# Keep-warm matmuls around the last batch's attention output projections on TensorE

A Trainium2 kernel in raw Bass, reviewed for correctness before it was run.

## The reference

~~~python
import numpy as np
import jax
import jax.numpy as jnp
def _softmax(x, axis=-1):
    return jax.nn.softmax(x, axis=axis)
def _gelu(x):
    return jax.nn.gelu(x, approximate=True)
def _silu(x):
    return jax.nn.silu(x)
def _sigmoid(x):
    return jax.nn.sigmoid(x)
def _layernorm(x, axis=-1, eps=1e-05):
    m = jnp.mean(x, axis=axis, keepdims=True)
    v = jnp.var(x, axis=axis, keepdims=True)
    return (x - m) / jnp.sqrt(v + eps)
def _scatter_add(tgt, idx, src, axis=0):
    return tgt.at[idx].add(src)
def _segment_sum(src, seg, n):
    return jax.ops.segment_sum(src, seg, n)
kernel_name = 'mk_decoder_postln_d1_seqx_r8_675d49'
def setup_inputs(seed: int=0):
    np.random.seed(seed)
    _w = jnp.asarray
    def _rec_inputs():
        import jax
        import jax.numpy as jnp
        _rk = jax.random.key(seed)
        x = -0.000125 + 0.9999 * jax.random.normal(jax.random.fold_in(_rk, 1), (4, 256, 256), jnp.float32)
        _lenS = 256 - jax.random.randint(jax.random.fold_in(_rk, 7), (4,), 0, max(1, 256 // 4) + 1, jnp.int32)
        _lenS2 = 256 - jax.random.randint(jax.random.fold_in(_rk, 8), (4,), 0, max(1, 256 // 4) + 1, jnp.int32)
        itok_BxS_13_99985 = jax.random.randint(jax.random.fold_in(_rk, 11), (4, 256), 13, 99986, jnp.int32)
        _ctx_2048P = jax.random.normal(jax.random.fold_in(_rk, 12), (4, 16, 256), jnp.float32)
        _ctx_2048c = jax.random.dirichlet(jax.random.fold_in(_rk, 512), 0.3 * jnp.ones((16,), jnp.float32), (4, 256))
        _ctx_2048t = jnp.einsum('bsk,bkd->bsd', _ctx_2048c, _ctx_2048P)
        _ctx_2048t = _ctx_2048t * jax.lax.rsqrt(jnp.mean(jnp.square(_ctx_2048t)) + 1e-12) * 0.953939
        ctx_2048 = 6.82029e-06 + 0.0200006 * (_ctx_2048t + 0.3 * jax.random.normal(jax.random.fold_in(_rk, 612), (4, 256, 256), jnp.float32))
        return (x, itok_BxS_13_99985, ctx_2048)
    x, itok_BxS_13_99985, ctx_2048 = _rec_inputs()
    def _L0_attn_setup():
        import math
        import jax, jax.numpy as jnp
        import numpy as np
        D_MODEL = 256
        NUM_HEADS = 16
        key = jax.random.key(seed)
        k1, k2, k3, k4, k5 = jax.random.split(key, 5)
        s = 1.0 / math.sqrt(D_MODEL)
        return {'in_features': jax.random.normal(k1, (2, 256, D_MODEL), dtype=jnp.float32), 'q_proj': jax.random.normal(k2, (D_MODEL, D_MODEL), dtype=jnp.float32) * s, 'k_proj': jax.random.normal(k3, (D_MODEL, D_MODEL), dtype=jnp.float32) * s, 'v_proj': jax.random.normal(k4, (D_MODEL, D_MODEL), dtype=jnp.float32) * s, 'o_proj': jax.random.normal(k5, (D_MODEL, D_MODEL), dtype=jnp.float32) * s}
    _L0_attn_all = _L0_attn_setup()
    _L0_attn_in = {k: v for k, v in _L0_attn_all.items() if k in ('q_proj', 'k_proj', 'v_proj', 'o_proj')}
    del _L0_attn_all
    def _L0_xattn_setup():
        import jax, jax.numpy as jnp
        import numpy as np
        B, S, D = (4, 512, 256)
        E = 4
        F = 1024 // E
        VOCAB = 12500
        key = jax.random.key(seed)
        k1, k2, k3, k4, k5 = jax.random.split(key, 5)
        hidden_states = jax.random.normal(k1, (B, S, D), dtype=jnp.float32)
        token_ids = jax.random.randint(k2, (B, S), 0, VOCAB, dtype=jnp.int64)
        Wg = jax.random.normal(k3, (E, F, D), dtype=jnp.float32) * 0.02
        Wu = jax.random.normal(k4, (E, F, D), dtype=jnp.float32) * 0.02
        Wd = jax.random.normal(k5, (E, D, F), dtype=jnp.float32) * 0.02
        return {'hidden_states': hidden_states, 'token_ids': token_ids, 'Wg': Wg, 'Wu': Wu, 'Wd': Wd}
    _L0_xattn_all = _L0_xattn_setup()
    _L0_xattn_in = {k: v for k, v in _L0_xattn_all.items() if k in ()}
    del _L0_xattn_all
    def _L0_ffn_setup():
        import jax, jax.numpy as jnp
        import numpy as np
        D_MODEL = 256
        D_FF = 1024
        N_EXPERTS = 4
        B, S = (2, 256)
        key = jax.random.key(seed)
        ks = jax.random.split(key, 6)
        scale = 0.02
        return {'hidden_states': jax.random.normal(ks[0], (B, S, D_MODEL), dtype=jnp.float32), 'Wr': jax.random.normal(ks[1], (D_MODEL, N_EXPERTS), dtype=jnp.float32) * scale, 'br': jnp.zeros((N_EXPERTS,), dtype=jnp.float32), 'Wg': jax.random.normal(ks[2], (N_EXPERTS, D_MODEL, D_FF), dtype=jnp.float32) * scale, 'Wu': jax.random.normal(ks[3], (N_EXPERTS, D_MODEL, D_FF), dtype=jnp.float32) * scale, 'Wd': jax.random.normal(ks[4], (N_EXPERTS, D_FF, D_MODEL), dtype=jnp.float32) * scale}
    _L0_ffn_all = _L0_ffn_setup()
    _L0_ffn_in = {k: v for k, v in _L0_ffn_all.items() if k in ('Wr', 'br', 'Wg', 'Wu', 'Wd')}
    del _L0_ffn_all
    return {'x': x, 'itok_BxS_13_99985': itok_BxS_13_99985, 'ctx_2048': ctx_2048, 'L0_attn_q_proj': _L0_attn_in['q_proj'], 'L0_attn_k_proj': _L0_attn_in['k_proj'], 'L0_attn_v_proj': _L0_attn_in['v_proj'], 'L0_attn_o_proj': _L0_attn_in['o_proj'], 'L0_ffn_Wr': _L0_ffn_in['Wr'], 'L0_ffn_br': _L0_ffn_in['br'], 'L0_ffn_Wg': _L0_ffn_in['Wg'], 'L0_ffn_Wu': _L0_ffn_in['Wu'], 'L0_ffn_Wd': _L0_ffn_in['Wd']}
def reference(x, itok_BxS_13_99985, ctx_2048, L0_attn_q_proj, L0_attn_k_proj, L0_attn_v_proj, L0_attn_o_proj, L0_ffn_Wr, L0_ffn_br, L0_ffn_Wg, L0_ffn_Wu, L0_ffn_Wd):
    import jax
    import jax.numpy as jnp
    def _L0_attn_ref(in_features, q_proj, k_proj, v_proj, o_proj):
        import math
        import jax, jax.numpy as jnp
        import numpy as np
        D_MODEL = 256
        NUM_HEADS = 16
        B, S, D = in_features.shape
        H = NUM_HEADS
        d_k = D // H
        def proj(W):
            return (in_features @ W.T).reshape(B, S, H, d_k).transpose(0, 2, 1, 3)
        Q, K, V = (proj(q_proj), proj(k_proj), proj(v_proj))
        scores = jnp.einsum('bhqd,bhkd->bhqk', Q, K) / math.sqrt(d_k)
        causal = jnp.triu(jnp.ones((S, S), dtype=bool), k=1)
        scores = jnp.where(causal, -jnp.inf, scores)
        attn = jax.nn.softmax(scores, axis=-1)
        out = jnp.einsum('bhqk,bhkd->bhqd', attn, V)
        out = out.transpose(0, 2, 1, 3).reshape(B, S, D)
        return out @ o_proj.T
    def _L0_xattn_ref(hidden_states, token_ids, Wg, Wu, Wd):
        import jax, jax.numpy as jnp
        import numpy as np
        B, S, D = (4, 512, 256)
        E = 4
        F = 1024 // E
        VOCAB = 12500
        tokens_per_expert = VOCAB // E
        tid = jnp.clip(token_ids, 0, VOCAB - 1)
        expert_ids = jnp.minimum(tid // tokens_per_expert, E - 1)
        out = jnp.zeros_like(hidden_states)
        for e in range(E):
            g = jax.nn.silu(jnp.einsum('bsd,fd->bsf', hidden_states, Wg[e]))
            u = jnp.einsum('bsd,fd->bsf', hidden_states, Wu[e])
            y = jnp.einsum('bsf,df->bsd', g * u, Wd[e])
            out = jnp.where((expert_ids == e)[..., None], y, out)
        return out
    def _L0_ffn_ref(hidden_states, Wr, br, Wg, Wu, Wd):
        import jax, jax.numpy as jnp
        import numpy as np
        D_MODEL = 256
        D_FF = 1024
        N_EXPERTS = 4
        B, S = (2, 256)
        b, s, d = hidden_states.shape
        x = hidden_states.reshape(-1, d)
        logits = x @ Wr + br
        probs = jax.nn.softmax(logits, axis=-1)
        top_w, top_idx = jax.lax.top_k(probs, 1)
        g = jnp.einsum('td,edf->tef', x, Wg)
        u = jnp.einsum('td,edf->tef', x, Wu)
        h = jax.nn.silu(g) * u
        y = jnp.einsum('tef,efd->ted', h, Wd)
        sel = jnp.take_along_axis(y, top_idx[:, :, None], axis=1)[:, 0]
        out = sel * top_w
        return out.reshape(b, s, d)
    x = _layernorm(x + _L0_attn_ref(x, L0_attn_q_proj, L0_attn_k_proj, L0_attn_v_proj, L0_attn_o_proj), axis=-1)
    x = _layernorm(x + _L0_xattn_ref(x, itok_BxS_13_99985, ctx_2048, ctx_2048, ctx_2048), axis=-1)
    x = _layernorm(x + _L0_ffn_ref(x, L0_ffn_Wr, L0_ffn_br, L0_ffn_Wg, L0_ffn_Wu, L0_ffn_Wd), axis=-1)
    return x
_drawn_inputs = setup_inputs
def setup_inputs(seed=0):
    import zlib
    import numpy as np
    out = dict(_drawn_inputs(seed))
    spreads = {'L0_ffn_br': (0.0, 0.8)}
    factors = {'L0_ffn_Wr': 5.642, 'L0_ffn_Wg': 4.766, 'L0_ffn_Wu': 4.685, 'L0_ffn_Wd': 4.697}
    for name, (base, spread) in spreads.items():
        noise = np.random.default_rng([zlib.crc32(name.encode()), seed]).standard_normal(out[name].shape)
        drawn = base * np.exp(spread * noise) if base else spread * noise
        out[name] = jnp.asarray(drawn.astype(out[name].dtype))
    for name, factor in factors.items():
        out[name] = (out[name] * factor).astype(out[name].dtype)
    return out
~~~

## The kernel before

This version passed the check below.

Parts that the change does not touch are left out, as marked.

~~~python
from contextlib import ExitStack
import numpy as np
import concourse.bass as bass
import concourse.mybir as mybir
F32, F16, BF16, I32, U8 = (mybir.dt.float32, mybir.dt.float16, mybir.dt.bfloat16, mybir.dt.int32,
                          mybir.dt.uint8)
ALU, ACT, AX = mybir.AluOpType, mybir.ActivationFunctionType, mybir.AxisListType
P = 128
B, S, D = 4, 256, 256
H, DK = 16, 16
E, F = 4, 1024
T = B * S
NT = T // P
TB = S // P
NK = D // P
NF = F // P
NS = NT + E - 1
NA = NT - TB
NSA = NA + E - 1
DENSE_AT = (3, 6)
assert NSA + TB == NS and len(DENSE_AT) == TB
G = 4
NG = H // G
PAIRS = H // 2
STEPS = B * NG
AHEAD = NG + 1
EARLY = STEPS - AHEAD - 2
SLOT = 64
LAST_T, LAST_O = (7, 6), (4, 5)
HEAD = 32
RINGO = 6
VW = DK + 1
VROW = H * VW + HEAD - VW + 1
ROW = D + 2
VOCAB_PART = 12500 // E
W_SCALE = 256.0
EPS = 1e-5
NEG = -3.0e38
PAD_TOKEN = 4096.0
NOWHERE = 8192.0
LOGIT_LAG = 6
PARTS = ((0, 6), (6, NS))
PART_BANK = (6, 7)
AHEAD3 = 3
NR3 = (E - 1) * T + NS * P
CH = 1024
NCTX = E * NK * D // CH
EW = 2 * NK * F + NF * D
NCH = NCTX + E * EW // CH
RING = 4
LATE = 7
WINDOW = 3
WARM_START, WARM_GAP = 30, 8
DOWN = 2 * NK * F
def build(nc, x_tok, xT, ids, wqkvT, woT, ctxT, Wr, br, Wf, out):
    ctx = ExitStack()
    with ctx:
        def sb(name, shape, dt):
            return ctx.enter_context(nc.sbuf_tensor(name, shape, dt))
        def sem(name):
            return ctx.enter_context(nc.semaphore(name))
        wf_hi8 = sb("wf_hi", [P, 2 * E * EW], U8)
        wf_lo8 = sb("wf_lo", [P, 2 * E * EW], U8)
        wf_hi, wf_lo = wf_hi8[:, :].bitcast(F16), wf_lo8[:, :].bitcast(F16)
        ring = sb("ring", [P, RING * CH], F32)
        xT_hi = sb("xT_hi", [P, NK * T], F16)
# ... lines 67 to 116 left out
        ARENA = 73504
# ... lines 118 to 140 left out
        QT = [QT0, QT1, wf_hi[:, tail:tail + H * S].rearrange("p (h t) -> p h t", h=H)]
        KT = [KT0, KT1, wf_hi[:, tail + H * S:].rearrange("p (h t) -> p h t", h=PAIRS)]
        Vs = carve([NT, VROW], F32)
        Pf = [carve([3, G * P], F32) for _ in range(2)]
        OS = [carve([S], F32) for _ in range(RINGO)]
# ... lines 146 to 155 left out
        XS = carve([NS, ROW], F32)
# ... lines 157 to 183 left out
        ps = ctx.enter_context(nc.psum_tensor("ps", [P, 8, 512], F32))
        def ps16(k, rows=slice(0, P)):
            return ps[rows, k, :].bitcast(F16)
        sorted2 = nc.dram_tensor("sorted2", [NSA * P, ROW], F32, kind="Internal").ap()
        sorted3 = nc.dram_tensor("sorted3", [NR3, ROW], F32, kind="Internal").ap()
# ... lines 189 to 199 left out
        s_rdy, maxed, mT_done, m_row = (sem(n) for n in (
            "s_rdy", "maxed", "mT_done", "m_row"))
        st_rdy, exped, av_rdy, o_sb, oS_rdy, o_norm = (sem(n) for n in (
            "st_rdy", "exped", "av_rdy", "o_sb", "oS_rdy", "o_norm"))
        oT_rdy, oT_hi, oT_lo, wo_rdy, res1, bn1, mv1, rs1, x1_rdy = (sem(n) for n in (
            "oT_rdy", "oT_hi", "oT_lo", "wo_rdy", "res1", "bn1", "mv1", "rs1", "x1_rdy"))
# ... lines 206 to 240 left out
        def chunk_dst(c, hi):
            if c < NCTX:
                return (ctx_hi if hi else ctx_lo)[:, c * CH:(c + 1) * CH]
            c -= NCTX
            return (wf_hi if hi else wf_lo)[:, c * CH:(c + 1) * CH]
        def chunk_src(c):
            return ring[:, (c % RING) * CH:(c % RING + 1) * CH]
# ... lines 248 to 252 left out
        ATT_LO = (0, 1, 1, 1, 1, 0, 1, 1, 1, 0, 1, 1, 0, 2, 0, 0)
        ATT_CHUNKS = sum(ATT_LO)
        RING_CHUNKS = NCH - LATE
        EC = EW // CH
        GU = 2 * NK * F // CH
        BETWEEN = 2 * TB
        ENDING = ((2,), (1, 1), (1, 1), (1, 1))
        assert len(ATT_LO) == STEPS and ATT_CHUNKS + BETWEEN + WINDOW + sum(map(sum, ENDING)) == NCH
        assert NCH - sum(map(sum, ENDING)) <= RING_CHUNKS < NCH - sum(map(sum, ENDING)) + RING
        CTX_AT = 8
        ORDER = [NCTX + e * EC + c for e in range(E) for c in range(GU)]
        ORDER = ORDER[:CTX_AT] + list(range(NCTX)) + ORDER[CTX_AT:]
        GATES = len(ORDER)
# ... lines 266 to 284 left out
        def _(sp):
# ... lines 286 to 324 left out
            n = used = 0
            for step in range(STEPS):
                if step % NG == NG - 2 and step + NG + 2 < STEPS:
                    max_rows(step // NG + 1)
                elif step == EARLY:
# ... lines 330 to 467 left out
        def _(act):
# ... lines 469 to 519 left out
            def o_copy(n):
                act.wait_ge(av_rdy, n + 1)
                if n >= RINGO:
                    act.wait_ge(oS_rdy, TB * ((n - RINGO) // NG + 1))
                a.activation(OS[n % RINGO], ps[:, 6, 0:S], ACT.Copy).then_inc(o_sb, 1)
            def o_hi(b):
                act.wait_ge(oT_rdy, b + 1)
# ... lines 527 to 543 left out
            n = 0
            for step in range(STEPS):
                b, g = divmod(step, NG)
                if step >= 2:
# ... lines 548 to 569 left out
                if b == 1 and g == 1:
                    o_hi(b - 1)
            o_copy(STEPS - 2)
            o_copy(STEPS - 1)
            for j in range(TB):
                act.wait_ge(oT_last, j + 1)
# ... lines 576 to 680 left out
        def _(dve):
# ... lines 682 to 896 left out
            n = 0
            for step in range(STEPS):
                b, g = divmod(step, NG)
                if step + AHEAD < STEPS and step != EARLY + 1:
                    if 1 <= b < B - 1 and g == 1:
                        maxima(*divmod(step + AHEAD, NG), between=lambda: outputs(b - 1, 0))
# ... lines 903 to 1112 left out
        def _(pe):
# ... lines 1114 to 1119 left out
            def three(dst, x_h, x_l, w_h, w_l, nk):
# ... lines 1121 to 1123 left out
                return last
            def keep_warm(n, moving, bank=6):
                for _ in range(n):
                    t.matmul(ps[:, bank, 0:moving.shape[-1]], ones[:, :], moving, start=True, stop=True)
# ... lines 1128 to 1148 left out
                      lambda k: wqkv_lo[:, k, 2 * D:3 * D], NK).then_inc(proj_v, 1)
            def stack_T(tt):
                j = tt % 2
                pe.wait_ge(qkv_lo, 2 * tt + 2)
                pe.wait_ge(qkv_hi, 3 * tt + 3)
                for a in range(PAIRS):
                    last = t.transpose(ps16(bank_kT(tt))[:, a * P:(a + 1) * P],
                                       Ks[j][:, 2 * a:2 * a + 2].rearrange("p h s c -> p (h s c)"), identH[:, :])
                last.then_inc(kT_rdy, 1)
                for a in range(PAIRS):
                    last = t.transpose(ps16(bank_qT(tt))[:, a * P:(a + 1) * P],
                                       Qs[j][:, 2 * a:2 * a + 2].rearrange("p h s c -> p (h s c)"), identH[:, :])
                last.then_inc(qT_rdy, 1)
            def scores(b, g):
                n = NG * b + g
                q, k = QT[b % 3], KT[b % 3]
                step = n - AHEAD
                if step == -1:
                    pe.wait_ge(qkv_lo, 2 * 2 * TB + 2)
                elif step >= 1:
                    if stacked_at(step - 1) is not None:
                        pe.wait_ge(kT_done, stacked_at(step - 1) + 1)
                    elif projected_at(step - 1) is not None:
                        pe.wait_ge(qkv_lo, 2 * projected_at(step - 1) + 2)
                if g == 0:
                    pe.wait_ge(kT_done, TB * (b + 1))
                    pe.wait_ge(q_even, TB * (b + 1))
                    pe.wait_ge(q_odd, TB * (b + 1))
                    if b >= 3:
                        pe.wait_ge(row_z, 1)
                if n >= 1:
                    pe.wait_ge(maxed, 2 * n - 1)
                for bank, qt, kt in ((0, 0, 0), (1, 1, 0), (2, 1, 1)):
                    if bank == 1 and n >= 1:
                        pe.wait_ge(maxed, 2 * n)
                    diag = qt == kt
                    if diag:
                        t.matmul(ps[:, bank, :], identB[:, :], maskS[:, :, :].rearrange("p a k -> p (a k)"),
                                 start=True, stop=False)
                    for i in range(G):
                        h = G * g + i
                        last = t.matmul(ps[:, bank, i * P:(i + 1) * P], q[:, h, qt * P:(qt + 1) * P],
                                        k[:, h // 2, kt * P:(kt + 1) * P], start=not diag,
                                        stop=(not diag) or i == G - 1)
                    if bank != 1:
                        last.then_inc(s_rdy, 1)
            def scores_T(b, g):
                n = NG * b + g
                q, k = QT[b % 3], KT[b % 3]
                if g == 0:
                    pe.wait_ge(m_row, 64 * (b + 1))
                for bank, kt, qt in ((3, 0, 0), (4, 0, 1), (5, 1, 1)):
                    if n >= 1 and bank == 3:
                        pe.wait_ge(exped, 2 * n - 1)
                    elif n >= 1 and bank == 4:
                        pe.wait_ge(exped, 2 * n)
                    diag = qt == kt
                    if diag:
                        t.matmul(ps[:, bank, :], identB[:, :], maskT[:, :, :].rearrange("p a k -> p (a k)"),
                                 start=True, stop=False)
                    for i in range(G):
                        h = G * g + i
                        last = t.matmul(ps[:, bank, i * P:(i + 1) * P], k[:, h // 2, kt * P:(kt + 1) * P],
                                        q[:, h, qt * P:(qt + 1) * P], start=not diag,
                                        stop=(not diag) or i == G - 1)
                    if bank != 4:
                        last.then_inc(st_rdy, 1)
            def values(n):
                b, g = divmod(n, NG)
                pe.wait_ge(exped, 2 * n + 2)
                if n >= 1:
                    pe.wait_ge(o_sb, n)
                for kt in range(TB):
                    for i in range(G):
                        at_ = (G * g + i) * VW
                        q = Pf[n % 2][:, 0:2, i * P:(i + 1) * P] if kt == 0 else Pf[n % 2][:, 2, i * P:(i + 1) * P]
                        last = t.matmul(ps[i * HEAD:(i + 1) * HEAD, 6, kt * P:S], Vs[:, TB * b + kt, at_:at_ + HEAD], q,
                                        start=kt == 0, stop=kt == TB - 1, tile_position=(0, i * HEAD))
                last.then_inc(av_rdy, 1)
            def out_S(b, qt):
                pe.wait_ge(o_sb, NG * (b + 1))
                if back_bank(b, qt) == 7:
                    if qt == 1:
                        pe.wait_ge(o_norm, TB * b + 1)
                    elif b == 0:
                        pe.wait_ge(q_even, NT - 1)
                        pe.wait_ge(q_odd, NT - 1)
                    else:
                        pe.wait_ge(res1, TB * b)
                elif b == B - 2:
                    pe.wait_ge(maxed, 2 * NG * B)
                for g in range(NG):
                    last = t.transpose(ps[:, back_bank(b, qt), g * P:(g + 1) * P],
                                       OS[(NG * b + g) % RINGO][:, qt * P:(qt + 1) * P], identF[:, :])
                last.then_inc(oS_rdy, 1)
            def out_T(b):
                pe.wait_ge(o_norm, TB * (b + 1))
                for j in range(TB):
                    for k in range(NK):
                        last = t.transpose(ps[:, out_bank(b), j * D + k * P:j * D + (k + 1) * P],
                                           On[:, j, k * P:(k + 1) * P], identF[:, :])
                last.then_inc(oT_rdy, 1)
            def out_project(b):
                pe.wait_ge(oT_lo, b + 1)
                if b == 0:
                    pe.wait_ge(w_lo, NK + 1)
                    pe.wait_ge(q_even, NT)
                    pe.wait_ge(q_odd, NT)
                for j in range(TB):
                    last = three(ps[:, project_bank(b), j * D:(j + 1) * D], lambda k: OT_hi[:, j, k], lambda k: OT_lo[:, j, k],
                                 lambda k: wo_hi[:, k], lambda k: wo_lo[:, k], NK)
                    last.then_inc(wo_rdy, 1)
            keep_warm(WARM_START, before[:, :])
            pe.wait_ge(x_lo, 1)
            pe.wait_ge(w_lo, NK)
            qkv(0)
            pe.wait_ge(cnt_sb, 1)
            qkv(1)
            stack_T(0)
            stack_T(1)
            pe.wait_ge(const_m, 1)
            scores(0, 0)
            pe.wait_ge(x_lo, 2)
            qkv(2)
            scores(0, 1)
            qkv(3)
            scores(0, 2)
            stack_T(2)
            scores(0, 3)
            experts = []
            def expert_numbers(n):
                for k in range(len(experts), n):
                    experts.append(pe.value_load(tile_i[0:1, 0, k:k + 1], min_val=0, max_val=E - 1))
            pe.wait_ge(tile_rdy, 1)
            expert_numbers(4)
            pe.wait_ge(x_lo, 3)
            pe.wait_ge(maxed, 2 * NG - 1)
            qkv(2 * TB)
            stack_T(3)
            expert_numbers(NSA)
            for step in range(STEPS):
                b, g = divmod(step, NG)
                if step == 0:
                    pe.wait_ge(const_m, 2)
                    pe.wait_ge(const_q2, 2)
                    for e in (kT_done, q_even, q_odd):
                        pe.wait_ge(e, 2 * TB)
                if step != 1:
                    scores_T(b, g)
                if b == B - 1 and g == 1:
                    out_S(b - 1, 0)
                    out_S(b - 1, 1)
                if b == B - 2 and g == 2:
                    out_T(b - 1)
                elif b == 1 and g == 2:
                    value_product(NT - 1)
                if step == 0:
                    scores(1, 0)
                    scores_T(0, 1)
                if step + AHEAD < STEPS and step != EARLY + 1:
                    scores(*divmod(step + AHEAD, NG))
                if 1 <= b < B - 1 and g == 1:
                    out_S(b - 1, 0)
                if b == B - 1 and g == project_at(b):
                    out_project(b - 1)
                if step >= 1:
                    values(step - 1)
                if 1 <= b < B - 1 and g == 1:
                    out_S(b - 1, 1)
                elif b == B - 1 and g == 1:
                    out_T(b - 1)
                if step == EARLY:
                    scores(B - 1, NG - 1)
                if 1 <= b < B - 1 and g == project_at(b):
                    out_project(b - 1)
                if stacked_at(step) is not None:
                    pe.wait_ge(maxed, 2 * (step + AHEAD) + 1)
                    stack_T(stacked_at(step))
                if projected_at(step) is not None:
                    pe.wait_ge(x_lo, projected_at(step) // TB + 1)
                    pe.wait_ge(maxed, 2 * (step + AHEAD) + 1)
                    qkv(projected_at(step))
                if b == 1 and g == 1:
                    out_T(b - 1)
            values(STEPS - 1)
            out_S(B - 1, 0)
            out_S(B - 1, 1)
            for j in range(TB):
                if j == 0:
                    pe.wait_ge(o_norm, TB * B - 1)
                    pe.wait_ge(res1, NT - TB)
                else:
                    pe.wait_ge(o_norm, TB * B)
                for k in range(NK):
                    last = t.transpose(ps[:, LAST_T[j], k * P:(k + 1) * P], On[:, j, k * P:(k + 1) * P], identF[:, :])
                last.then_inc(oT_last, 1)
            for j in range(TB):
                pe.wait_ge(oT_lo_last, j + 1)
                three(ps[:, LAST_O[j], 0:D], lambda k: OT_hi[:, j, k], lambda k: OT_lo[:, j, k],
                      lambda k: wo_hi[:, k], lambda k: wo_lo[:, k], NK).then_inc(wo_rdy, 1)
            def selected(w, k, expert):
                return w[:, bass.ds(expert * (NK * D) + k * D, D)]
            def every(w, half, k):
                return w[:, :].rearrange("p (e k d) -> p e k d", e=E, k=NK)[:, 2 * half:2 * half + 2, k, :]
            def dense_T(j, half):
                pe.wait_ge(bh, 2 * j + half + 1)
                for c in range(4):
                    rows = dense_h(j, 2 * half + c // NK)
                    last = t.transpose(ps[:, (2, 7)[half], c * P:(c + 1) * P], rows[:, (c % NK) * P:(c % NK + 1) * P],
                                       identF[:, :])
                last.then_inc(bhT, 1)
            expert_numbers(NSA)
            for s in range(NS + LOGIT_LAG):
                if s < NS:
                    k = sorted_of(s)
                    if k is not None:
                        pe.wait_ge(ld2[k], 16)
                    else:
                        pe.wait_ge(x1_rdy, NA + dense_of(s) + 1)
                    if s >= 1:
                        pe.wait_ge(a2lo, s)
                    for k in range(NK):
                        last = t.transpose(ps[:, 0, k * P:(k + 1) * P], XS[:, s, k * P:(k + 1) * P], identF[:, :])
                    last.then_inc(a2T, 1)
                i = s - 1
                k, j = (sorted_of(i), dense_of(i)) if 0 <= i < NS else (None, None)
                if k is not None or j is not None:
                    pe.wait_ge(a2lo, i + 1)
                    if i == 0:
                        pe.wait_ge(c_lo, CTX_AT + NCTX)
                    elif dense_of(i - 1) is None:
                        pe.wait_ge(h2, sorted_before(i))
                    else:
                        pe.wait_ge(bh, 2 * dense_before(i) - 1)
                if k is not None:
                    three(ps[:, 1, 0:D], lambda k: a_hi[i % 2][:, k], lambda k: a_lo[i % 2][:, k],
                          lambda c: selected(ctx_hi, c, experts[k]), lambda c: selected(ctx_lo, c, experts[k]),
                          NK).then_inc(z_rdy, 1)
                if j is not None:
                    for half in range(2):
                        if half == 1 and j >= 1:
                            pe.wait_ge(bhlo, 2 * j)
                        three(ps[:, (1, 7)[half], :].rearrange("p (e d) -> p e d", e=2),
                              lambda k: a_hi[i % 2][:, k], lambda k: a_lo[i % 2][:, k],
                              lambda c: every(ctx_hi, half, c), lambda c: every(ctx_lo, half, c),
                              NK).then_inc(bz, 1)
                i = s - 2
                k, j = (sorted_of(i), dense_of(i)) if 0 <= i < NS else (None, None)
                if i >= 1 and i < NS:
                    if dense_of(i - 1) is None:
                        pe.wait_ge(h2lo, sorted_before(i))
                    else:
                        pe.wait_ge(bhlo, 2 * dense_before(i) - 1)
                if k is not None:
                    pe.wait_ge(h2, k + 1)
                    for c in range(NK):
                        last = t.transpose(ps[:, 2, c * P:(c + 1) * P], hh_s[:, c * P:(c + 1) * P], identF[:, :])
                    last.then_inc(h2T, 1)
                if j is not None:
                    dense_T(j, 0)
                    dense_T(j, 1)
                i = s - 3
                k, j = (sorted_of(i), dense_of(i)) if 0 <= i < NS else (None, None)
                if i == 1:
                    pe.wait_ge(res1, NT)
                elif i >= 2 and i < NS:
                    pe.wait_ge(r2, i - 1)
                if k is not None:
                    pe.wait_ge(h2lo, k + 1)
                    three(ps[:, (3, 4)[i % 2], 0:D], lambda k: hs_hi[:, k], lambda k: hs_lo[:, k],
                          lambda c: selected(ctx_hi, c, experts[k]), lambda c: selected(ctx_lo, c, experts[k]),
                          NK).then_inc(y2, 1)
                if j is not None:
                    for c in range(NF):
                        if c % 4 == 0:
                            pe.wait_ge(bhlo, 2 * j + c // 4 + 1)
                        for m, (xs, ws) in enumerate(((h_hi, ctx_hi), (h_hi, ctx_lo), (h_lo, ctx_hi))):
                            last = t.matmul(ps[:, (3, 4)[i % 2], 0:D], xs[:, c], ws[:, c * D:(c + 1) * D],
                                            start=(c == 0 and m == 0), stop=(c == NF - 1 and m == 2))
                    last.then_inc(y2, 1)
                i = s - LOGIT_LAG
                if 0 <= i < NS:
                    if i == 0:
                        pe.wait_ge(in_r, 32)
                    pe.wait_ge(x2T_sb, i + 1)
                    part = sum(i >= last for _, last in PARTS)
                    bank, col = PART_BANK[part], i - PARTS[part][0]
                    for k in range(NK):
                        last = t.matmul(ps[:, bank, col * E:(col + 1) * E], x2T[:, k], wr_sb[:, k, :],
                                        start=(k == 0), stop=(k == NK - 1))
                    last.then_inc(lg_rdy, 1)
                i = s - 5
                if 0 <= i < NS:
                    pe.wait_ge(x2_rdy, i + 1)
                    if i >= 1:
                        pe.wait_ge(x2T_sb, i)
                    for k in range(NK):
                        last = t.transpose(ps[:, 5, k * P:(k + 1) * P], XS[:, i, k * P:(k + 1) * P], identF[:, :])
                    last.then_inc(x2T_rdy, 1)
                for part, (first, last) in enumerate(PARTS[:-1]):
                    if s == last + LOGIT_LAG:
                        pe.wait_ge(oh_rdy, part + 2)
                        count(PART_BANK[part], first, last)
            pe.wait_ge(oh_rdy, len(PARTS) + 1)
            count(PART_BANK[-1], *PARTS[-1])
            def expert_of(i):
                e = pe.value_load(tile_i[0:1, 1, i:i + 1], min_val=0, max_val=E - 1)
                return pe.snap(e * (2 * EW))
            def weights(base, at_, n):
                cols = bass.ds(base + 2 * at_, 2 * n)
                return wf_hi8[:, cols].bitcast(F16), wf_lo8[:, cols].bitcast(F16)
            def addressed(pairs, stationary):
                for w in pairs:
                    for half in w:
                        pe.lower_ap(half, for_matmul_weights=stationary)
            def x_T3(i):
                pe.wait_ge(ld3[i], 16)
                if i >= 1:
                    pe.wait_ge(a3lo, i)
                for k in range(NK):
                    last = t.transpose(ps[:, 6, k * P:(k + 1) * P], XS[:, i, k * P:(k + 1) * P], identF[:, :])
                last.then_inc(a3T, 1)
            def gate_up(i, half, base):
                p = i % 2
                if i >= 1:
                    pe.wait_ge(h3, 2 * i + half - 1)
                for n in range(2):
                    ws = [weights(base, (n * NK + k) * F + (4 * half + c) * P, P) for c in range(4) for k in range(NK)]
                    for j, (hi, lo) in enumerate(ws):
                        c, k = divmod(j, NK)
                        if j % 3 == 0:
                            addressed(ws[j:j + 3], True)
                        dst = ps[:, 2 * half + n, c * P:(c + 1) * P]
                        t.matmul(dst, hi, a_hi[p][:, k], start=k == 0, stop=False)
                        t.matmul(dst, hi, a_lo[p][:, k], start=False, stop=False)
                        last = t.matmul(dst, lo, a_hi[p][:, k], start=False, stop=k == NK - 1)
                    last.then_inc((gu_a, gu_b)[half], 1)
            def down(i, base):
                if i == 0:
                    pe.wait_ge(c_lo, NCH)
                else:
                    pe.wait_ge(r3, i)
                hs, ls = h_of(i)
                ws = [weights(base, DOWN + c * D, D) for c in range(NF)]
                for c, (hi, lo) in enumerate(ws):
                    if c % 4 == 0:
                        pe.wait_ge(h3lo, 2 * i + c // 4 + 1)
                    if c % 3 == 0:
                        addressed(ws[c:c + 3], False)
                    t.matmul(ps[:, 7, 0:D], hs[:, c], hi, start=c == 0, stop=False)
                    t.matmul(ps[:, 7, 0:D], hs[:, c], lo, start=False, stop=False)
                    last = t.matmul(ps[:, 7, 0:D], ls[:, c], hi, start=False, stop=c == NF - 1)
                last.then_inc(y3, 1)
            pe.wait_ge(pos_rdy, len(PARTS) + 1)
            keep_warm(2 * WARM_GAP, wf_hi[:, 0:512])
            pe.wait_ge(tile_rdy, 2)
            bases = [expert_of(0)]
            pe.wait_ge(scat3, 16 * NS)
            keep_warm(WARM_GAP // 2 + 2, wf_hi[:, 0:512])
            pe.wait_ge(c_lo, GATES)
            pe.wait_ge(lg_sb, len(PARTS))
            x_T3(0)
            keep_warm(WARM_GAP // 2, wf_hi[:, 0:512], bank=4)
            for i in range(NS):
                pe.wait_ge(a3lo, i + 1)
                gate_up(i, 0, bases[i])
                if i + 1 < NS:
                    x_T3(i + 1)
                    bases.append(expert_of(i + 1))
                if i == AHEAD3:
                    down(1, bases[1])
                gate_up(i, 1, bases[i])
                if i == 2:
                    down(0, bases[0])
                elif i >= 3:
                    down(i - 1, bases[i - 1])
            down(NS - 1, bases[NS - 1])
def kernel(x, itok_BxS_13_99985, ctx_2048, L0_attn_q_proj, L0_attn_k_proj, L0_attn_v_proj, L0_attn_o_proj,
           L0_ffn_Wr, L0_ffn_br, L0_ffn_Wg, L0_ffn_Wu, L0_ffn_Wd):
    import concourse.bacc as bacc
    from concourse.bass_utils import run_bass_kernel_spmd
    def chunked(w):
        w = np.asarray(w)
        return w.reshape(-1, P, w.shape[-1]).transpose(1, 0, 2)
    x = np.asarray(x)
    xf = x.reshape(T, D)
    wqkv = np.concatenate([np.asarray(w).T for w in (L0_attn_q_proj, L0_attn_k_proj, L0_attn_v_proj)], axis=1)
    ctx_e = [chunked(np.asarray(ctx_2048)[e].T).reshape(P, -1) for e in range(E)]
    wf = [np.concatenate([chunked(np.asarray(w)[e]).reshape(P, -1) for w in (L0_ffn_Wg, L0_ffn_Wu, L0_ffn_Wd)],
                         axis=1) for e in range(E)]
    arrays = {
        "x_tok": chunked(xf),
        "xT": chunked(xf.T),
        "ids": np.asarray(itok_BxS_13_99985).reshape(NT, P).T,
        "wqkvT": chunked(wqkv),
        "woT": chunked(np.asarray(L0_attn_o_proj).T),
        "ctxT": np.concatenate(ctx_e, axis=1),
        "Wr": chunked(L0_ffn_Wr),
        "br": np.asarray(L0_ffn_br),
        "Wf": np.concatenate(wf, axis=1),
    }
    arrays = {k: np.ascontiguousarray(a) for k, a in arrays.items()}
    nc = bacc.Bacc("TRN2", target_bir_lowering=False, num_devices=1)
    args = [nc.dram_tensor(k, a.shape, mybir.dt.from_np(a.dtype), kind="ExternalInput").ap()
            for k, a in arrays.items()]
    out = nc.dram_tensor("out", (T, D), F32, kind="ExternalOutput").ap()
# ... lines 1555 to 1558 left out
~~~

## The change

After the last batch's two output projections, TensorE idles until the first sorted tile of the cross-attention stage is ready, so its clock gate may fall back to half rate. The change fills those gaps with dummy matmuls: four after the first projection and `WARM_GAP` (eight) after the second. They reuse `keep_warm`, whose result in bank 6 is thrown away, with the already converted start of `wf_hi` as moving operand. A wait on `o_sb` holds them until ScalarE has copied the last attention values out of bank 6.

~~~diff
--- before.py
+++ after.py
@@ -1345,8 +1345,10 @@
             for j in range(TB):
                 pe.wait_ge(oT_lo_last, j + 1)
                 three(ps[:, LAST_O[j], 0:D], lambda k: OT_hi[:, j, k], lambda k: OT_lo[:, j, k],
                       lambda k: wo_hi[:, k], lambda k: wo_lo[:, k], NK).then_inc(wo_rdy, 1)
+                pe.wait_ge(o_sb, STEPS)
+                keep_warm((4, WARM_GAP)[j], wf_hi[:, 0:512])
             def selected(w, k, expert):
                 return w[:, bass.ds(expert * (NK * D) + k * D, D)]
             def every(w, half, k):
                 return w[:, :].rearrange("p (e k d) -> p e k d", e=E, k=NK)[:, 2 * half:2 * half + 2, k, :]
~~~

## The check

The check is the build for the chip, then a run in the instruction-level simulator with its race detector on. The run must end, and the outputs must be finite and agree with the reference within bounds. The ways it can end:

A. it passes
B. a data race: two accesses to the same memory (SBUF, PSUM or DRAM) that nothing orders, a PSUM bank conflict among them
C. a semaphore race: a wait that different increments can meet, or an increment or clear that is not ordered with a wait and can change what the wait sees
D. deadlock or hang: instructions wait on each other for ever, whether the build finds the cycle, the simulator stops, or the run times out
E. NaN or inf turns up in an output or on the way
F. wrong values: finite, but they differ from the reference by more than the check allows
G. a read of memory that was never written or still holds another tile's data, or an access out of bounds
H. the build refuses the kernel: no space, an operand or instruction that the hardware rules do not allow, or a check of the builder such as low-precision accumulation
I. the chip stops the program with an error

## The review, before the run

The change adds only PE instructions, so the questions are what `keep_warm` reads, what it overwrites, and whether the new wait covers both.

**PSUM bank 6 (the place that deserves the least trust).** `keep_warm` defaults to `bank=6` and writes `ps[:, 6, 0:512]` with `start=True`, which is the whole bank on all 128 partitions. Three uses of bank 6 are close by.

1. `values(n)` writes it and `o_copy(n)` on ScalarE reads it. The new `pe.wait_ge(o_sb, STEPS)` covers this use. It was already covered: `out_S(B - 1, 0)` waits `o_sb >= NG * B = 16 = STEPS` earlier in the same PE stream. The new wait therefore orders nothing new.

2. `LAST_T, LAST_O = (7, 6), (4, 5)`. The loop just above transposes `On[:, j]` into `ps[:, LAST_T[j], ...]`, so j = 0 goes to bank 7 and j = 1 goes to bank 6, columns 0..255. Both transposes are issued before either projection.

3. The router logits later use bank 6 through `PART_BANK = (6, 7)`. They come from PE after these matmuls in program order and begin with `start=True`, so they are safe.

Tracing the second use through the new code:
- PE transposes j = 0 into bank 7 and j = 1 into bank 6, and `oT_last` reaches 2.
- ScalarE takes `oT_last >= j + 1` in turn. The hi half, and the lo half signalled by `oT_lo_last`, must both be formed from the transposed fp32 values, which exist only in PSUM.
- PE at j = 0 waits `oT_lo_last >= 1`. That proves bank 7 has been consumed and says nothing about bank 6.
- PE runs `three(ps[:, 4, 0:D], ...)`, passes the `o_sb` wait at once, and issues four 512-column matmuls into bank 6.
- The wait that would prove bank 6 consumed is `oT_lo_last >= 2`. It stands at the head of trip j = 1, after those four matmuls.

So in trip j = 0 the dummy writes and the j = 1 split's reads of bank 6 have no order between them. Only timing separates them. The six 256-column matmuls of `three` take roughly 0.65 µs warm, by the Trainium skill's TensorE page. One ScalarE pass and one further split pass over 256 columns, queued behind j = 0's own split, take about as long or longer. If the dummies win, OT for the second 128 tokens of the last batch becomes column sums of `wf_hi`. Even if the reads win, a happens-before detector sees a write and a read of the same bytes unordered. It is also a same-bank access by two engines, which the skill's PSUM page describes as a collision error.

The j = 1 burst of eight is safe in bank 6. It follows `oT_lo_last >= 2`, after both halves of both tiles have been split.

**`wf_hi[:, 0:512]`.** This lies in the first weight chunk, eighth or earlier in `ORDER`, and that chunk is converted during attention (`ATT_CHUNKS` is 12). The older keep-warm calls with this operand come after `pe.wait_ge(c_lo, CTX_AT + NCTX)`. The new ones come before it, so their order hangs on earlier waits, possibly on `o_sb` if ScalarE writes the hi half. The omitted lines do not settle this. It is a lesser suspicion, and it would also be a race. The third Q/K slot sits at `tail`, away from columns 0..511.

**Semaphores.** `o_sb` gets one increment per `o_copy`, 16 in all, and is already 16 here. No increment is added or removed. `wo_rdy` still fires on the last matmul of each `three`, before the dummies.

**Deadlock.** The only new wait is already met, so none arises.

**Banks 4 and 5.** The projections' results are not touched by the dummies, and the consumers of `wo_rdy` are unaffected.

**Shapes and rules.** `ones` by an F16 `[128, 512]` operand into one fp32 bank is the form used elsewhere in the kernel. The sums are finite.

Chances: A 5%, B 87%, C 1%, D 1%, E 1%, F 4%, G 1%, H 0%, I 0%.

Forecast: B

## The result

The version failed with a data race.

~~~text
PsumBankConflict: PSUM bank conflict (core 0): PE WRITE(ps) and the earlier Activation READ(ps) both use PSUM bank 6, partitions 0-31, and nothing orders them: the earlier instruction is Activation instruction #103 and engine PE is only synchronized with Activation instructions through #102. Two engines may not access one 2048-byte PSUM bank within the same 32-partition quadrant at the same time, reads included and whether or not their bytes overlap (here partitions 0-127 on Activation and 0-127 on PE): the bank is one single-ported RAM per partition and the hardware does not arbitrate. On trn2 the NEFF runs to completion and NRT reports TRAINIUM_NC_ERROR_TYPE_PSUM_COLLISION (NRT_EXEC_COMPLETED_WITH_ERR, code 1004), a colliding read can return corrupted data and a colliding Activation or DVE write is mostly dropped; measured for every pairing of a PE write, an Activation read or write and a DVE read or write in one block, clean across quadrants and across banks. Order the two with a semaphore wait, or put them on different banks. (neuron-cc's scheduler fences such pairs, in a pass concourse does not run; Tile serializes the accesses to each PSUM bank.)
Prior Instruction I-849 : ACT Activation wait:S[oT_last]>=2 out=[dt.float16@arena_set+34624:[[36752, 128], [1, 256]]] in=[dt.float32@ps_set+3072:[[4096, 128], [1, 256]], 0, 1, 0] func=ActivationFunctionType.Copy  update:S[oT_hi_last]++1
Current Instruction I-3325 :  PE Matmult wait:S[o_sb]>=16 out=[dt.float32@ps_set+3072:[[4096, 128], [1, 512]]] in=[dt.float16@wf_hi_set:[[24576, 128], [1, 512]], dt.float16@ones_set:[[128, 128], [1, 128]]] start_tensor_calc=True stop_tensor_calc=True tile_size=(128, 128) tile_position=(0, 0) 
~~~

## The repair

A later version passed the same check. Against the failing version:

~~~diff
--- before.py
+++ after.py
@@ -1340,20 +1340,19 @@
                 else:
                     pe.wait_ge(o_norm, TB * B)
                 for k in range(NK):
                     last = t.transpose(ps[:, LAST_T[j], k * P:(k + 1) * P], On[:, j, k * P:(k + 1) * P], identF[:, :])
                 last.then_inc(oT_last, 1)
             for j in range(TB):
                 pe.wait_ge(oT_lo_last, j + 1)
                 three(ps[:, LAST_O[j], 0:D], lambda k: OT_hi[:, j, k], lambda k: OT_lo[:, j, k],
                       lambda k: wo_hi[:, k], lambda k: wo_lo[:, k], NK).then_inc(wo_rdy, 1)
-                pe.wait_ge(o_sb, STEPS)
-                keep_warm((4, WARM_GAP)[j], wf_hi[:, 0:512])
+            keep_warm(WARM_GAP, wf_hi[:, 0:512], bank=3)
             def selected(w, k, expert):
                 return w[:, bass.ds(expert * (NK * D) + k * D, D)]
             def every(w, half, k):
                 return w[:, :].rearrange("p (e k d) -> p e k d", e=E, k=NK)[:, 2 * half:2 * half + 2, k, :]
             def dense_T(j, half):
                 pe.wait_ge(bh, 2 * j + half + 1)
                 for c in range(4):
                     rows = dense_h(j, 2 * half + c // NK)
                     last = t.transpose(ps[:, (2, 7)[half], c * P:(c + 1) * P], rows[:, (c % NK) * P:(c % NK + 1) * P],
@@ -1366,18 +1365,20 @@
                     if k is not None:
                         pe.wait_ge(ld2[k], 16)
                     else:
                         pe.wait_ge(x1_rdy, NA + dense_of(s) + 1)
                     if s >= 1:
                         pe.wait_ge(a2lo, s)
                     for k in range(NK):
                         last = t.transpose(ps[:, 0, k * P:(k + 1) * P], XS[:, s, k * P:(k + 1) * P], identF[:, :])
                     last.then_inc(a2T, 1)
+                    if s < 3:
+                        keep_warm((4, 2, 2)[s], wf_hi[:, 0:512], bank=6)
                 i = s - 1
                 k, j = (sorted_of(i), dense_of(i)) if 0 <= i < NS else (None, None)
                 if k is not None or j is not None:
                     pe.wait_ge(a2lo, i + 1)
                     if i == 0:
                         pe.wait_ge(c_lo, CTX_AT + NCTX)
                     elif dense_of(i - 1) is None:
                         pe.wait_ge(h2, sorted_before(i))
                     else:
~~~

## Which parts matter

Each of these was run through the same check:

- only the part of the repair at lines 1349 to 1350 (from `pe.wait_ge(o_sb, STEPS)`) of the failing version: passed the check
- only the part of the repair at lines 1375 to 1375 (from `i = s - 1`) of the failing version: failed with a data race, as before

## Why

The cause is the pair of lines added inside the projection loop:

`pe.wait_ge(o_sb, STEPS)`
`keep_warm((4, WARM_GAP)[j], wf_hi[:, 0:512])`

`keep_warm` defaults to `bank=6`, and `LAST_T, LAST_O = (7, 6), (4, 5)` puts the j = 1 transpose of the last batch into that same bank. PE issues both transposes before the projection loop. When trip j = 0 starts, bank 6 therefore holds the second tile of `On`, and nothing that PE has waited for shows that it has been split.

**Order of events.**
- On ScalarE, `o_copy(STEPS - 1)` is followed by the loop that waits `act.wait_ge(oT_last, j + 1)`. The instruction in the message waits `S[oT_last]>=2`, so it belongs to j = 1. It reads `ps_set+3072`, and 3072 / 512 = 6. It then increments `oT_hi_last`.
- On PE, trip j = 0 waits `oT_lo_last >= 1`, runs `three` into bank 4, waits `o_sb >= 16`, and writes 512 columns from `ps_set+3072`.
- `o_sb` reaches 16 at `o_copy(STEPS - 1)`, which stands before the j = 1 copy in ScalarE's own stream. It cannot prove anything about that later copy. PE had in any case passed the same value in `out_S(B - 1, 0)`, since NG * B = 16.
- The wait that speaks of the second tile, `oT_lo_last >= 2`, stands at the head of trip j = 1, after the four dummies.

So PE's knowledge of ScalarE stops just before the j = 1 copy, which is the message: synchronized through #102, while the read is #103. That #102 is the j = 0 copy is an inference, because that part of the ScalarE code is left out.

**What the repair does.** The part at lines 1349 to 1350 passed alone. It removes both lines and issues one `keep_warm(WARM_GAP, wf_hi[:, 0:512], bank=3)` after the loop. Two things that bear on the order change:
- The dummies now follow `oT_lo_last >= 2`.
- They no longer touch bank 6. As far as the printed code shows, bank 3 was last used by `scores_T` for the exponentials, and `values(STEPS - 1)` waits `exped >= 32`. Its next visible use on PE is the `(3, 4)[i % 2]` product, later in PE order.

This is a cure: the conflicting access is gone. The dropped `o_sb` wait added no order.

The part at line 1375, the new `keep_warm` calls for s < 3, failed alone with the same race. It adds warming and has nothing to do with the fault. Its dummies use bank 6 and pass in the full repair. By then PE has passed `oT_lo_last >= 2` and a further wait on `ld2` or `x1_rdy`.

**What is not settled.** The later position and the new bank were never tried apart. Keeping the dummies in place on bank 3, or moving them after the loop on bank 6, might each suffice (not run). The message names only the ScalarE read. Whether the lo split's read of bank 6 also raced is not shown, nor is whether the j = 1 burst was clean, because the message reports one conflict.

## On a chip

Yes, when the two accesses meet: the Trainium skill's page "PSUM — Partial Sum Buffer" reports that a TensorE write overlapping a ScalarE read in one bank and quadrant raises the collision error, status 1004, and that the read mostly returns wrong data. By the code alone, dummies that land wholly before the split would replace the second tile's transposed attention output and give wrong values with no collision. How often the timing would fall that way is not shown.

## The review in hindsight

The review was right. The deciding step was to look up bank 6 in `LAST_T` and then ask which wait proves the j = 1 tile consumed: "That proves bank 7 has been consumed and says nothing about bank 6." It also saw that the new `o_sb` wait was already met and ordered nothing new.

One count is wrong: it states `ATT_CHUNKS` is 12, but `ATT_LO` sums to 11. This does no harm, because `ORDER` begins with `NCTX`, the chunk that holds columns 0..511 of `wf_hi`. Its lesser suspicion about that operand is closed for the place after the loop by the run of lines 1349 to 1350, which reads the same columns before the `c_lo` wait and passes. The j = 0 place, before `oT_lo_last >= 2`, was not tried apart.

## What to carry to other kernels

A dummy matmul is a real write to its whole output region, so list every tenant of the bank at the new place, including results issued ahead for a later loop trip. A wait says nothing about what its producer does after that increment; check that each earlier read of the bank, on every engine that reads it, is ordered before the increment. By the tool message the unit of a conflict on trn2 is the bank and 32-partition quadrant, whether or not the bytes overlap, so an unused-looking scratch bank needs the same proof as a live one.
